# A change to a kernel

A Trainium2 kernel in raw Bass. Each change is traced through the code before it is run; then its result is given, and at the end why.

## The inputs

From the reference program:

~~~python
kernel_name = 'mk_xattn_ffn_d1_seqx_r4_92d52c'
~~~

The reference program's inputs, by name, type and shape:

~~~text
x: float32 [16, 256, 512]
ctx_2048: float32 [16, 256, 512]
L0_ffn_W1: float32 [2048, 512]
L0_ffn_W2: float32 [512, 2048]
~~~

## The kernel

This version passes the check below. Parts that the changes do not touch are left out, as marked.

~~~python
import concourse.bass as bass
from concourse import mybir
from contextlib import ExitStack
B, S, D = 16, 256, 512
HEADS = 8
DH = S // HEADS
F = 2048
P = 128
TILES = B * S // P
TH = P // DH
NC = D // P
UNITS = NC * TH
FC = F // D
FG = F // P
RING = 4
STACK = 16 * 3
EPS = 1e-5
# ... lines 18 to 23 stand in the diff
    def __init__(self, i, b, looped):
        self.i, self.b, self.looped = i, b, looped
    def has(self, off):
        return self.looped or 0 <= RING * self.i + self.b + off < TILES
    def at(self, per_tile, off, more):
        return self.i * (RING * per_tile) + (per_tile * (self.b + off) + more)
    def lap(self, off, each):
        return self.i * each + each * ((self.b + off) // RING + 1)
    def ring(self, off):
        return (self.b + off) % RING
def wait(engine, sem, slot, per_tile, off, more):
    value = slot.at(per_tile, off, more)
    if slot.looped or value > 0:
        engine.wait_ge(sem, value)
def wait_alone(engine, sem, slot, per_tile, off, more, passed):
    wait(engine, sem, slot, per_tile, off, more)
    if slot.looped:
        engine.sem_inc(passed, 1)
def build(nc, x, ctx_in, w1, w2, out):
    f32 = mybir.dt.float32
    f16 = mybir.dt.float16
    ALU = mybir.AluOpType
    ACT = mybir.ActivationFunctionType
    AX = mybir.AxisListType
# ... lines 48 to 51 left out
    w1_v = w1.rearrange("(g p) d -> p g d", p=P)
    w2_v = w2.rearrange("(g p) f -> p g f", p=P)
    stack = ExitStack()
    with stack:
        def sb(name, shape, dt):
            return stack.enter_context(nc.sbuf_tensor(name, shape, dt))
        def pb(name, shape, dt):
            return stack.enter_context(nc.psum_tensor(name, shape, dt))
        def sem(name):
            return stack.enter_context(nc.semaphore(name))
        xs = sb("xs", [P, RING, D], f32)
        xr = sb("xr", [P, 2, D], f32)
        cs = sb("cs", [P, RING, D], f32)
        xn = sb("xn", [P, 2, D], f32)
        qh = sb("qh", [P, 2, D], f16)
        ql = sb("ql", [P, 2, D], f16)
        kh = sb("kh", [P, 2, D], f16)
        kl = sb("kl", [P, 2, D], f16)
# ... lines 70 to 89 stand in the diff
        cparts = sb("cparts", [P, RING, 2, UNITS], f16)
        crow = sb("crow", [2 * UNITS, 2, P], f16)
        bn1 = sb("bn1", [P, RING, 6], f32)
        mv1 = sb("mv1", [P, RING, 2], f32)
        sm1 = sb("sm1", [P, RING, 8], f32)
        bn2 = sb("bn2", [P, RING, 6], f32)
        mv2 = sb("mv2", [P, RING, 2], f32)
        sm2 = sb("sm2", [P, RING, 8], f32)
        hmx = sb("hmx", [P, RING, FC], f32)
        sm3 = sb("sm3", [P, RING, 8], f32)
        wst = sb("wst", [P, 2, 12], f32)
        half = sb("half", [P, 1], f32)
        ones = sb("ones", [P, DH], f32)
        idf = sb("idf", [P, P], f32)
        idh = sb("idh", [P, P], f16)
        NEGMU, VEPS, RSTD, GABS, GALL, GC, INVG, ESC = range(8)
        AM, AMC, RQ, SQ, HZ = range(3, 8)
        HMAX, HS, HR, QS, FO = range(5)
        st = [pb(f"st{k}", [P, D], f32) for k in range(2)]
        mxp = [pb(f"mxp{k}", [P, D], f32) for k in range(2)]
        pv = pb("pv", [P, D], f32)
        dn = pb("dn", [P, D], f32)
        bank_a = pb("bank_a", [P, D], f32)
        bank_b = pb("bank_b", [P, D], f32)
        x_loaded = [sem(f"x_loaded{r}") for r in range(RING)]
        c_loaded = [sem(f"c_loaded{r}") for r in range(RING)]
        xr_loaded = [sem(f"xr_loaded{r}") for r in range(2)]
        k_stacked = [sem(f"k_stacked{r}") for r in range(RING)]
        q_stacked = [sem(f"q_stacked{r}") for r in range(RING)]
        c_stacked = [sem(f"c_stacked{r}") for r in range(RING)]
        y_stored = [sem(f"y_stored{r}") for r in range(2)]
        consts = sem("consts")
        consts0 = sem("consts0")
        passed = sem("passed")
        ln1 = sem("ln1")
        LN1 = 9
        ln1p = sem("ln1p")
        kh_done = sem("kh_done")
        qh_done = sem("qh_done")
        mx_done = sem("mx_done")
        max_done = sem("max_done")
        cpart_done = sem("cpart_done")
        ct_done = sem("ct_done")
        ct_evac = sem("ct_evac")
        vt_done = sem("vt_done")
        vt_evac = sem("vt_evac")
        st_done = sem("st_done")
# ... lines 137 to 144 stand in the diff
        f1_done = sem("f1_done")
        tanh_done = sem("tanh_done")
        gate_done = sem("gate_done")
        hmax = sem("hmax")
        HM = 9
        hq_done = sem("hq_done")
        ht_done = sem("ht_done")
        ht_evac = sem("ht_evac")
        f2_done = sem("f2_done")
        y_done = sem("y_done")
        w_loaded = [sem(f"w_loaded{k}") for k in range(2)]
# ... lines 156 to 163 left out
        def _(sp):
# ... lines 165 to 170 left out
            def run(slot, loads=True):
                if slot.has(2):
# ... lines 173 to 177 left out
                    wait(sp, ln1p, slot, 4, 2, 4)
                    for g, part in enumerate((qh, qh, ql)):
                        sp.dma_start(qs[DH * g:DH * (g + 1), r, :, :], part[:, k, :]).then_inc(q_stacked[r], 16)
                if slot.has(3) and loads:
                    load(slot, 3)
                if slot.has(0):
                    k = slot.ring(0) % 2
                    wait_alone(sp, ln2p, slot, 4, -2, 1, passed)
                    sp.dma_start(xr[:, k, :], x_t[slot.at(1, 0, 0), :, :]).then_inc(xr_loaded[k], 16)
                if slot.has(1):
                    r, k = slot.ring(1), slot.ring(1) % 2
                    wait(sp, ct_evac, slot, 1, 1, 1)
                    sp.dma_start(qs[3 * DH:3 * DH + 2, r, :, :].rearrange("o h m -> o (h m)"), crow[:, k, :]).then_inc(c_stacked[r], 16)
                if slot.has(-2):
                    wait_alone(sp, y_done, slot, 1, -2, 1, passed)
                    sp.dma_start(o_t[slot.at(1, -2, 0), :, :], ys[:, slot.ring(-2) % 2, :]).then_inc(y_stored[slot.ring(-2) % 2], 16)
            for r in range(2):
                sp.sem_inc(y_stored[r], 16)
# ... lines 196 to 206 stand in the diff
            with sp.Fori(0, LOOPS) as i:
                for b in range(2, 2 + RING):
                    run(Slot(i, b, True))
            for s in range(2 + LOOPS * RING, TILES + 2):
# ... lines 211 to 216 stand in the diff
            pool.memset(idh[:, :], 0.0).then_inc(consts0, 1)
            pool.memset(ones[:, :], 1.0).then_inc(consts, 1)
            pool.memset(half[:, :], -0.5).then_inc(consts, 1)
            pool.wait_ge(consts0, 2)
            for m in (idf, idh):
                pool.affine_select(out=m[:, :], in_=m[:, :], compare_op=ALU.not_equal, fill=1.0,
                                   base=0, pattern=[[-1, P]], channel_multiplier=1).then_inc(consts, 1)
# ... lines 224 to 267 stand in the diff
                pool.wait_ge(w_step, WS * k + 1)
                pool.partition_all_reduce(wst[:, k, 5:6], wst[:, k, 4:5], P, REDUCE_ADD).then_inc(w_sum, 1)
# ... lines 270 to 277 left out
        def _(act):
            def exp(slot, u):
                c, h = divmod(u, TH)
# ... lines 281 to 340 stand in the diff
                act.wait_ge(w_loaded[k], 16)
                for q in range(4):
                    if q + 4 * k:
                        act.wait_ge(w_abs, q + 4 * k)
                    act.activation(hu[:, :], wraw[:, q * F:(q + 1) * F], ACT.Abs,
                                   accum_out=wst[:, k, q:q + 1]).then_inc(w_abs, 1)
                for g in range(16):
                    bank = (bank_a, bank_b)[g % 2]
                    act.wait_ge(w_t, 16 * k + g + 1)
                    dst = w1t[:, :, g * P:(g + 1) * P] if k == 0 else w2t[:, g, :].rearrange("p (c t) -> p c t", t=P)
                    act.activation(dst, bank[:, :].rearrange("p (c t) -> p c t", t=P), ACT.Copy, bias=-MAGIC).then_inc(w_evac, 1)
# ... lines 352 to 355 left out
                    run(Slot(i, b, True))
            for s in range(30, TILES + 2):
# ... lines 358 to 445 stand in the diff
                sm = sm3[:, r, :]
                hz = sm2[:, r, HZ:HZ + 1]
                wait(dve, hmax, slot, HM, off, 4)
                dve.tensor_reduce(out=sm[:, HMAX:HMAX + 1], in_=hmx[:, r, :], axis=AX.X, op=ALU.max).then_inc(hmax, 1)
                wait(dve, hmax, slot, HM, off, 5)
                dve.tensor_scalar(sm[:, HS:HS + 1], sm[:, HMAX:HMAX + 1], hz, 1e-5, ALU.mult, ALU.max).then_inc(hmax, 1)
                wait(dve, hmax, slot, HM, off, 6)
                dve.reciprocal(sm[:, HR:HR + 1], sm[:, HS:HS + 1]).then_inc(hmax, 1)
# ... lines 454 to 493 stand in the diff
                n = [WS * k]
                def step(ins):
                    n[0] += 1
                    ins.then_inc(w_step, 1)
                dve.wait_ge(w_abs, 4 * (k + 1))
                w = wst[:, k, :]
                step(dve.tensor_reduce(out=w[:, 4:5], in_=w[:, 0:4], axis=AX.X, op=ALU.add))
                dve.wait_ge(w_sum, k + 1)
                step(dve.tensor_scalar(w[:, 6:7], w[:, 5:6], 1.0 / (F * D), 1e-5, ALU.mult, ALU.max))
                dve.wait_ge(w_step, n[0])
# ... lines 504 to 512 stand in the diff
            with dve.Fori(0, 7) as i:
                for b in range(2, 2 + RING):
# ... lines 515 to 518 left out
        def _(pe):
            pe.wait_ge(consts, 5)
            def scores(slot, u):
                c, h = divmod(u, TH)
                r = slot.ring(0)
                if u == 0:
                    pe.wait_ge(c_stacked[r], slot.lap(0, 16))
# ... lines 526 to 631 stand in the diff
                pe.wait_ge(w_step, WS * k + 6)
                for g in range(16):
                    n = 16 * k + g
                    bank = (bank_a, bank_b)[g % 2]
# ... lines 636 to 643 stand in the diff
            run(Slot(0, 1, False))
            with pe.Fori(0, 7) as i:
# ... lines 646 to 649 left out
def kernel(x, ctx_2048, L0_ffn_W1, L0_ffn_W2):
# ... lines 651 to 655 left out
    for name, a in (("x", x), ("ctx", ctx_2048), ("w1", L0_ffn_W1), ("w2", L0_ffn_W2)):
        arrays[name] = np.ascontiguousarray(a)
        args.append(nc.dram_tensor(name, a.shape, mybir.dt.from_np(arrays[name].dtype), kind="ExternalInput").ap())
    args.append(nc.dram_tensor("out", x.shape, mybir.dt.float32, kind="ExternalOutput").ap())
    build(nc, *args)
    return run_bass_kernel_spmd(nc, [arrays], core_ids=[0]).results[0]["out"]
~~~

## The check

Each version is built for the chip and then run in the instruction-level simulator with its race detector on. The run must end, and the outputs must be finite and agree with the reference within bounds. A version can fail by a data race, a semaphore race, a deadlock, NaN or inf, wrong values, a read of memory that it has not written, or a refusal by the build. The simulator fills memory that was never written with NaN and refuses most reads of bytes that still belong to an earlier tile. The race detector takes semaphore waits and drains, with what follows from them, as order. Queue order serves between TensorE's matmuls and transposes, except in the row-tile case below; on another engine it does not order a compute instruction's write after an earlier compute instruction's read, whatever the distance. It also counts as data races, when nothing orders them, two engines on one PSUM bank and 32-partition quadrant, reads included; two matmuls from different row tiles of one tiling mode into one bank and quadrant; and two Pool instructions in which different Q7 cores both read or both write the same 16 partitions, the cores being counted from each operand's start partition. A wait on an engine's compute instruction covers its earlier compute instructions. Most reads of SBUF or PSUM bytes last written under another tensor's name are refused, padding included.

## Change 1, to the kernel above

~~~diff
--- before.py
+++ after.py
@@ -18,6 +18,19 @@
 MAGIC = 12582912.0
 LEVELS = 127.0
 SCALE = DH ** -0.5
+PLAN = dict(
+    prepare=[-31], all_reduce=[-31], rstd=[-30], xn=[-30], key_scale=[-29], kh=[-28], qh=[-28], kl=[-27], ql=[-27],
+    maxima=list(range(-22, -6)),
+    vt=[-8], vt_evac=[-8], cparts=[-6], ct=[-5], ct_evac=[-5],
+    values=[5, 9, 13, 17], sums=[5, 6, 7, 8, 13, 14, 15, 16], denominators=[11, 19],
+    pv_evac=[18], invert=[20], attend=[21], residual=[22], norm2=[23], norm2b=[24], rstd2=[24], xn2=[24],
+    scale2=[26], quantise=[27], xqt=[28], xqt_evac=[28],
+    first=[29, 30, 31, 32], tanh=[29, 30, 31, 32], gate=[30, 31, 32, 33], hidden_max=[30, 31, 32, 33],
+    hidden_scale=[34], hidden_quantise=[35, 36, 37, 38], ht=[36, 37, 38, 39], ht_evac=[36, 37, 38, 39],
+    second=[37, 38, 39, 40], finish=[41],
+)
+def due(u, step):
+    return [(-(at // UNITS), n) for n, at in enumerate(PLAN[step]) if at % UNITS == u]
 REDUCE_MAX = bass.bass_isa.ReduceOp.max
 REDUCE_ADD = bass.bass_isa.ReduceOp.add
 class Slot:
@@ -70,20 +83,21 @@
         ks = sb("ks", [P, RING, TH, D], f16)
         qs = sb("qs", [P, RING, TH, D], f16)
         vt = sb("vt", [P, 2, NC, P], f32)
-        probs = sb("probs", [P, 2, TH, D], f32)
+        probs = sb("probs", [P, NC, TH, D], f32)
         pvs = sb("pvs", [P, 2, D], f32)
-        dns = sb("dns", [P, 2, D], f32)
+        dspread = sb("dspread", [P, D // DH, DH], f32)
+        rspread = sb("rspread", [P, D // DH], f32)
         rden = sb("rden", [P, D], f32)
         att = sb("att", [P, 2, D], f32)
         x1 = sb("x1", [P, RING, D], f32)
         xn2 = sb("xn2", [P, D], f32)
-        xqm = sb("xqm", [P, D], f32)
+        xqm = sb("xqm", [P, 2, D], f32)
         xqt = sb("xqt", [P, NC, P], f16)
         th = sb("th", [P, 2, D], f32)
         hu = sb("hu", [P, F], f32)
         hqt = sb("hqt", [P, FG, P], f16)
         ys = sb("ys", [P, 2, D], f32)
-        wraw = sb("wraw", [P, F * D // P], f32)
+        wraw = probs[:, :, :, :].rearrange("p c h m -> p (c h m)")
         w1t = sb("w1t", [P, NC, F], f16)
         w2t = sb("w2t", [P, FG, D], f16)
         mx = sb("mx", [P, RING, UNITS], f32)
@@ -137,8 +151,10 @@
         exp_done = sem("exp_done")
         pv_done = sem("pv_done")
         pv_evac = sem("pv_evac")
+        sum_done = sem("sum_done")
+        dn_done = sem("dn_done")
         ln2 = sem("ln2")
-        LN2 = 14
+        LN2 = 13
         ln2p = sem("ln2p")
         xqt_done = sem("xqt_done")
         xqt_evac = sem("xqt_evac")
@@ -196,11 +212,11 @@
             first = Slot(0, -3, False)
             load(first, 3)
             load(first, 4)
-            sp.dma_start(wraw[:, :].rearrange("p (g d) -> p g d", d=D), w1_v).then_inc(w_loaded[0], 16)
+            sp.dma_start(wraw.rearrange("p (g d) -> p g d", d=D), w1_v).then_inc(w_loaded[0], 16)
             run(Slot(0, -2, False), loads=False)
             run(Slot(0, -1, False))
             sp.wait_ge(w_t, 16)
-            sp.dma_start(wraw[:, :].rearrange("p (g f) -> p g f", f=F), w2_v).then_inc(w_loaded[1], 16)
+            sp.dma_start(wraw.rearrange("p (g f) -> p g f", f=F), w2_v).then_inc(w_loaded[1], 16)
             run(Slot(0, 0, False))
             run(Slot(0, 1, False))
             LOOPS = 6
@@ -211,6 +227,22 @@
                 run(Slot(LOOPS, s - LOOPS * RING, False))
             for r in range(2):
                 sp.wait_ge(y_stored[r], 16 * (TILES // 2 + 1))
+        def uses(*steps):
+            return sorted((PLAN[step][n], sem, per_tile, m) for step, n, sem, per_tile, m in steps)
+        BANK_A = uses(*[("ht", g, ht_evac, FC, g + 1) for g in range(FC)], ("vt", 0, vt_evac, 1, 1),
+                      ("ct", 0, ct_evac, 1, 1), ("xqt", 0, xqt_evac, 1, 1),
+                      ("first", 1, gate_done, FC, 2), ("first", 3, gate_done, FC, 4))
+        BANK_B = uses(("first", 0, gate_done, FC, 1), ("first", 2, gate_done, FC, 3), ("second", 0, y_done, 1, 1))
+        def bank_free(engine, users, slot, off, at):
+            before = []
+            for place, done, per_tile, m in users:
+                laps = (at - place - 1) // UNITS
+                before.append((place + UNITS * laps, laps, done, per_tile, m))
+            for back in range(3):
+                for place, laps, done, per_tile, m in sorted(before, key=lambda x: -x[0]):
+                    if slot.has(off + laps - back):
+                        wait(engine, done, slot, per_tile, off + laps - back, m)
+                        return
         @block.gpsimd
         def _(pool):
             pool.memset(idf[:, :], 0.0).then_inc(consts0, 1)
@@ -224,44 +256,74 @@
             pool.wait_ge(consts, 4)
             pool.memset(ks[3 * DH:P, :, :, :], -1.0).then_inc(consts, 1)
             pool.wait_ge(consts, 5)
+            def all_reduce(slot, off):
+                sm = sm1[:, slot.ring(off), :]
+                wait_alone(pool, ln1, slot, LN1, off, 2, passed)
+                pool.partition_all_reduce(sm[:, GALL:GALL + 1], sm[:, GABS:GABS + 1], P, REDUCE_MAX).then_inc(ln1p, 1)
+            def rstd(slot, off):
+                sm = sm1[:, slot.ring(off), :]
+                wait_alone(pool, ln1, slot, LN1, off, 5, passed)
+                pool.tensor_tensor(sm[:, RSTD:RSTD + 1], sm[:, VEPS:VEPS + 1], half[:, :], ALU.pow).then_inc(ln1p, 1)
+            def normalise(slot, off):
+                r, k = slot.ring(off), slot.ring(off) % 2
+                sm = sm1[:, r, :]
+                wait_alone(pool, ln1p, slot, 4, off, 2, passed)
+                wait_alone(pool, qh_done, slot, 1, off - 2, 1, passed)
+                pool.tensor_scalar(xn[:, k, :], xs[:, r, :], sm[:, NEGMU:NEGMU + 1], sm[:, RSTD:RSTD + 1],
+                                   ALU.add, ALU.mult).then_inc(ln1p, 1)
+            def query_low(slot, off):
+                k = slot.ring(off) % 2
+                wait_alone(pool, qh_done, slot, 1, off, 1, passed)
+                if slot.has(off - 2):
+                    pool.wait_ge(q_stacked[slot.ring(off - 2)], slot.lap(off - 2, STACK))
+                pool.tensor_tensor(ql[:, k, :], xn[:, k, :], qh[:, k, :], ALU.subtract).then_inc(ln1p, 1)
+            def pair_sum(slot, off, n):
+                pair, h = divmod(n, TH)
+                if h == 0:
+                    wait_alone(pool, pv_done, slot, NC, off, 2 * pair + 1, passed)
+                wait(pool, exp_done, slot, UNITS, off, TH * (2 * pair + 1) + h + 1)
+                pool.tensor_tensor(probs[:, 2 * pair, h, :], probs[:, 2 * pair, h, :], probs[:, 2 * pair + 1, h, :],
+                                   ALU.add).then_inc(sum_done, 1)
+            def residual(slot, off):
+                r = slot.ring(off)
+                wait_alone(pool, ln2, slot, LN2, off, 4, passed)
+                pool.wait_ge(xr_loaded[r % 2], slot.i * 32 + 16 * ((slot.b + off) // 2 + 1))
+                pool.tensor_tensor(x1[:, r, :], att[:, r % 2, :], xr[:, r % 2, :], ALU.add).then_inc(ln2p, 1)
+            def rstd2(slot, off):
+                sm = sm2[:, slot.ring(off), :]
+                wait(pool, ln2, slot, LN2, off, 8)
+                pool.tensor_tensor(sm[:, RSTD:RSTD + 1], sm[:, VEPS:VEPS + 1], half[:, :], ALU.pow).then_inc(ln2p, 1)
+            def normalise2(slot, off):
+                r = slot.ring(off)
+                sm = sm2[:, r, :]
+                wait_alone(pool, ln2p, slot, 4, off, 2, passed)
+                pool.tensor_scalar(xn2[:, :], x1[:, r, :], sm[:, NEGMU:NEGMU + 1], sm[:, RSTD:RSTD + 1],
+                                   ALU.add, ALU.mult).then_inc(ln2p, 1)
+            def quantise(slot, off):
+                r = slot.ring(off)
+                wait_alone(pool, ln2, slot, LN2, off, 12, passed)
+                pool.tensor_scalar(xqm[:, r % 2, :], xn2[:, :], sm2[:, r, SQ:SQ + 1], MAGIC, ALU.mult, ALU.add).then_inc(ln2p, 1)
+            def hidden_quantise(slot, off, g):
+                if g == 0:
+                    wait_alone(pool, hmax, slot, HM, off, 8, passed)
+                pool.tensor_scalar(hu[:, g * D:(g + 1) * D], hu[:, g * D:(g + 1) * D], sm3[:, slot.ring(off), QS:QS + 1], MAGIC,
+                                   ALU.mult, ALU.add).then_inc(hq_done, 1)
             def run(slot):
-                if slot.has(2):
-                    r, k = slot.ring(2), slot.ring(2) % 2
-                    sm = sm1[:, r, :]
-                    wait_alone(pool, ln1, slot, LN1, 2, 2, passed)
-                    pool.partition_all_reduce(sm[:, GALL:GALL + 1], sm[:, GABS:GABS + 1], P, REDUCE_MAX).then_inc(ln1p, 1)
-                    wait(pool, ln1, slot, LN1, 2, 5)
-                    pool.tensor_tensor(sm[:, RSTD:RSTD + 1], sm[:, VEPS:VEPS + 1], half[:, :], ALU.pow).then_inc(ln1p, 1)
-                    wait(pool, ln1p, slot, 4, 2, 2)
-                    wait_alone(pool, qh_done, slot, 1, 0, 1, passed)
-                    pool.tensor_scalar(xn[:, k, :], xs[:, r, :], sm[:, NEGMU:NEGMU + 1], sm[:, RSTD:RSTD + 1],
-                                       ALU.add, ALU.mult).then_inc(ln1p, 1)
-                if slot.has(-2):
-                    r = slot.ring(-2)
-                    wait_alone(pool, hmax, slot, HM, -2, 8, passed)
-                    for g in range(FC):
-                        pool.tensor_scalar(hu[:, g * D:(g + 1) * D], hu[:, g * D:(g + 1) * D], sm3[:, r, QS:QS + 1], MAGIC,
-                                           ALU.mult, ALU.add).then_inc(hq_done, 1)
-                if slot.has(2):
-                    r, k = slot.ring(2), slot.ring(2) % 2
-                    wait(pool, qh_done, slot, 1, 2, 1)
-                    if slot.looped or slot.has(0):
-                        pool.wait_ge(q_stacked[slot.ring(0)], slot.lap(0, STACK))
-                    pool.tensor_tensor(ql[:, k, :], xn[:, k, :], qh[:, k, :], ALU.subtract).then_inc(ln1p, 1)
-                if slot.has(-1):
-                    r = slot.ring(-1)
-                    sm = sm2[:, r, :]
-                    wait(pool, ln2, slot, LN2, -1, 5)
-                    pool.wait_ge(xr_loaded[r % 2], slot.i * 32 + 16 * ((slot.b - 1) // 2 + 1))
-                    pool.tensor_tensor(x1[:, r, :], att[:, r % 2, :], xr[:, r % 2, :], ALU.add).then_inc(ln2p, 1)
-                    wait(pool, ln2, slot, LN2, -1, 9)
-                    pool.tensor_tensor(sm[:, RSTD:RSTD + 1], sm[:, VEPS:VEPS + 1], half[:, :], ALU.pow).then_inc(ln2p, 1)
-                    wait_alone(pool, ln2p, slot, 4, -1, 2, passed)
-                    pool.tensor_scalar(xn2[:, :], x1[:, r, :], sm[:, NEGMU:NEGMU + 1], sm[:, RSTD:RSTD + 1],
-                                       ALU.add, ALU.mult).then_inc(ln2p, 1)
-                    wait(pool, ln2, slot, LN2, -1, 13)
-                    wait_alone(pool, xqt_done, slot, 1, -2, 1, passed)
-                    pool.tensor_scalar(xqm[:, :], xn2[:, :], sm[:, SQ:SQ + 1], MAGIC, ALU.mult, ALU.add).then_inc(ln2p, 1)
+                def each(step, do, numbered=False):
+                    for off, n in due(u, step):
+                        if slot.has(off):
+                            do(slot, off, n) if numbered else do(slot, off)
+                for u in range(UNITS):
+                    each("residual", residual)
+                    each("rstd2", rstd2)
+                    each("xn2", normalise2)
+                    each("quantise", quantise)
+                    each("hidden_quantise", hidden_quantise, True)
+                    each("all_reduce", all_reduce)
+                    each("rstd", rstd)
+                    each("xn", normalise)
+                    each("ql", query_low)
+                    each("sums", pair_sum, True)
             run(Slot(0, -2, False))
             run(Slot(0, -1, False))
             for k in range(2):
@@ -281,60 +343,66 @@
                 r = slot.ring(0)
                 if u == 0:
                     wait(act, ln1, slot, LN1, 0, 8)
-                if h == 0:
-                    wait(act, pv_done, slot, NC, 0, c - 1)
+                if u % (2 * TH) == 0:
+                    wait(act, dn_done, slot, 2, -1, c // 2 + 1)
                 wait(act, st_done, slot, UNITS, 0, u + 1)
-                act.activation(probs[:, c % 2, h, :], st[u % 2][:, :], ACT.Exp, scale=sm1[:, r, ESC:ESC + 1]).then_inc(exp_done, 1)
+                act.activation(probs[:, c, h, :], st[u % 2][:, :], ACT.Exp, scale=sm1[:, r, ESC:ESC + 1]).then_inc(exp_done, 1)
+            def values_evac(slot, off):
+                wait(act, pv_done, slot, NC, off, NC)
+                act.copy(pvs[:, slot.ring(off) % 2, :], pv[:, :]).then_inc(pv_evac, 1)
+            def key_high(slot, off):
+                r, k = slot.ring(off), slot.ring(off) % 2
+                if slot.has(off - 2):
+                    act.wait_ge(k_stacked[slot.ring(off - 2)], slot.lap(off - 2, STACK))
+                wait(act, ln1, slot, LN1, off, 7)
+                act.activation(kh[:, k, :], cs[:, r, :], ACT.Copy, scale=sm1[:, r, INVG:INVG + 1]).then_inc(kh_done, 1)
+            def query_high(slot, off):
+                k = slot.ring(off) % 2
+                if slot.has(off - 2):
+                    act.wait_ge(q_stacked[slot.ring(off - 2)], slot.lap(off - 2, STACK))
+                wait(act, ln1p, slot, 4, off, 3)
+                act.copy(qh[:, k, :], xn[:, k, :]).then_inc(qh_done, 1)
+            def hidden_evac(slot, off, g):
+                wait(act, ht_done, slot, FC, off, g + 1)
+                act.activation(hqt[:, NC * g:NC * (g + 1), :], bank_a[:, :].rearrange("p (c t) -> p c t", t=P),
+                               ACT.Copy, bias=-MAGIC).then_inc(ht_evac, 1)
+            def values_t_evac(slot, off):
+                wait(act, vt_done, slot, 1, off, 1)
+                wait(act, pv_done, slot, NC, off - 2, NC)
+                act.copy(vt[:, slot.ring(off) % 2, :, :], bank_a[:, :].rearrange("p (c t) -> p c t", t=P)).then_inc(vt_evac, 1)
+            def maxima_evac(slot, off):
+                wait(act, ct_done, slot, 1, off, 1)
+                if slot.has(off - 2):
+                    act.wait_ge(c_stacked[slot.ring(off - 2)], slot.lap(off - 2, 16))
+                act.copy(crow[:, slot.ring(off) % 2, :], bank_a[0:2 * UNITS, 0:P // 2].bitcast(f16)).then_inc(ct_evac, 1)
+            def tokens_evac(slot, off):
+                wait(act, xqt_done, slot, 1, off, 1)
+                act.activation(xqt[:, :, :], bank_a[:, :].rearrange("p (c t) -> p c t", t=P),
+                               ACT.Copy, bias=-MAGIC).then_inc(xqt_evac, 1)
+            def tanh(slot, off, fc):
+                bank = (bank_b, bank_a)[fc % 2]
+                wait(act, f1_done, slot, FC, off, fc + 1)
+                wait(act, gate_done, slot, FC, off, fc - 1)
+                if fc == 0:
+                    wait(act, ln2, slot, LN2, off, 13)
+                act.activation(th[:, fc % 2, :], bank[:, :], ACT.Tanh,
+                               scale=sm2[:, slot.ring(off), HZ:HZ + 1]).then_inc(tanh_done, 1)
             def run(slot):
+                def each(step, do, numbered=False):
+                    for off, n in due(u, step):
+                        if slot.has(off):
+                            do(slot, off, n) if numbered else do(slot, off)
                 for u in range(UNITS):
                     if slot.has(0):
                         exp(slot, u)
-                    if slot.has(-1) and u == 2:
-                        k = slot.ring(-1) % 2
-                        wait(act, pv_done, slot, NC, -1, NC)
-                        act.copy(pvs[:, k, :], pv[:, :]).then_inc(pv_evac, 1)
-                        act.copy(dns[:, k, :], dn[:, :]).then_inc(pv_evac, 1)
-                    if slot.has(2) and u == 3:
-                        r, k = slot.ring(2), slot.ring(2) % 2
-                        if slot.has(0):
-                            act.wait_ge(k_stacked[slot.ring(0)], slot.lap(0, STACK))
-                        wait(act, ln1, slot, LN1, 2, 7)
-                        act.activation(kh[:, k, :], cs[:, r, :], ACT.Copy, scale=sm1[:, r, INVG:INVG + 1]).then_inc(kh_done, 1)
-                    if slot.has(2) and u == 4:
-                        k = slot.ring(2) % 2
-                        if slot.has(0):
-                            act.wait_ge(q_stacked[slot.ring(0)], slot.lap(0, STACK))
-                        wait(act, ln1p, slot, 4, 2, 3)
-                        act.copy(qh[:, k, :], xn[:, k, :]).then_inc(qh_done, 1)
-                    if slot.has(-2) and 3 <= u < 3 + FC:
-                        g = u - 3
-                        wait(act, ht_done, slot, FC, -2, g + 1)
-                        act.activation(hqt[:, NC * g:NC * (g + 1), :], bank_a[:, :].rearrange("p (c t) -> p c t", t=P),
-                                       ACT.Copy, bias=-MAGIC).then_inc(ht_evac, 1)
-                    if slot.has(1) and u == 7:
-                        k = slot.ring(1) % 2
-                        wait(act, vt_done, slot, 1, 1, 1)
-                        wait(act, pv_done, slot, NC, -1, NC)
-                        act.copy(vt[:, k, :, :], bank_a[:, :].rearrange("p (c t) -> p c t", t=P)).then_inc(vt_evac, 1)
-                    if slot.has(1) and u == 9:
-                        k = slot.ring(1) % 2
-                        wait(act, ct_done, slot, 1, 1, 1)
-                        if slot.has(-1):
-                            act.wait_ge(c_stacked[slot.ring(-1)], slot.lap(-1, 16))
-                        act.copy(crow[:, k, :], bank_a[0:2 * UNITS, 0:P // 2].bitcast(f16)).then_inc(ct_evac, 1)
-                    if slot.has(-1) and u == 10:
-                        wait(act, xqt_done, slot, 1, -1, 1)
-                        act.activation(xqt[:, :, :], bank_a[:, :].rearrange("p (c t) -> p c t", t=P),
-                                       ACT.Copy, bias=-MAGIC).then_inc(xqt_evac, 1)
-                    if slot.has(-1) and 11 <= u < 11 + FC:
-                        fc = u - 11
-                        bank = (bank_b, bank_a)[fc % 2]
-                        wait(act, f1_done, slot, FC, -1, fc + 1)
-                        wait(act, gate_done, slot, FC, -1, fc - 1)
-                        if fc == 0:
-                            wait(act, ln2, slot, LN2, -1, 14)
-                        act.activation(th[:, fc % 2, :], bank[:, :], ACT.Tanh,
-                                       scale=sm2[:, slot.ring(-1), HZ:HZ + 1]).then_inc(tanh_done, 1)
+                    each("pv_evac", values_evac)
+                    each("ct_evac", maxima_evac)
+                    each("kh", key_high)
+                    each("qh", query_high)
+                    each("ht_evac", hidden_evac, True)
+                    each("vt_evac", values_t_evac)
+                    each("xqt_evac", tokens_evac)
+                    each("tanh", tanh, True)
             run(Slot(0, -2, False))
             run(Slot(0, -1, False))
             for k in range(2):
@@ -358,88 +426,87 @@
                 run(Slot(7, s - 28, False))
         @block.vector
         def _(dve):
-            def prepare(slot):
-                r = slot.ring(2)
+            def prepare(slot, off):
+                r = slot.ring(off)
                 sm = sm1[:, r, :]
-                dve.wait_ge(x_loaded[r], slot.lap(2, 16))
+                dve.wait_ge(c_loaded[r], slot.lap(off, 16))
+                dve.wait_ge(x_loaded[r], slot.lap(off, 16))
                 dve.bn_stats(bn1[:, r, :], xs[:, r, :]).then_inc(ln1, 1)
-                dve.wait_ge(c_loaded[r], slot.lap(2, 16))
                 dve.tensor_reduce(out=sm[:, GABS:GABS + 1], in_=cs[:, r, :], axis=AX.X, op=ALU.max,
                                   apply_absolute_value=True).then_inc(ln1, 1)
-                wait_alone(dve, ln1, slot, LN1, 2, 1, passed)
+                wait_alone(dve, ln1, slot, LN1, off, 1, passed)
                 dve.bn_aggr(mv1[:, r, :], bn1[:, r, :]).then_inc(ln1, 1)
-                wait(dve, ln1, slot, LN1, 2, 3)
+                wait(dve, ln1, slot, LN1, off, 3)
                 dve.tensor_scalar(sm[:, NEGMU:NEGMU + 1], mv1[:, r, 0:1], -1.0, None, ALU.mult).then_inc(ln1, 1)
                 dve.tensor_scalar(sm[:, VEPS:VEPS + 1], mv1[:, r, 1:2], EPS, None, ALU.add).then_inc(ln1, 1)
-            def key_scale(slot):
-                r = slot.ring(2)
-                sm = sm1[:, r, :]
-                wait(dve, ln1p, slot, 4, 2, 1)
+            def key_scale(slot, off):
+                sm = sm1[:, slot.ring(off), :]
+                wait(dve, ln1p, slot, 4, off, 1)
                 dve.tensor_scalar(sm[:, GC:GC + 1], sm[:, GALL:GALL + 1], 1e-30, None, ALU.max).then_inc(ln1, 1)
-                wait(dve, ln1, slot, LN1, 2, 6)
+                wait(dve, ln1, slot, LN1, off, 6)
                 dve.reciprocal(sm[:, INVG:INVG + 1], sm[:, GC:GC + 1]).then_inc(ln1, 1)
                 dve.tensor_scalar(sm[:, ESC:ESC + 1], sm[:, GC:GC + 1], SCALE, None, ALU.mult).then_inc(ln1, 1)
-            def key_low(slot):
-                r, k = slot.ring(2), slot.ring(2) % 2
-                wait(dve, kh_done, slot, 1, 2, 1)
+            def key_low(slot, off):
+                r, k = slot.ring(off), slot.ring(off) % 2
+                wait(dve, kh_done, slot, 1, off, 1)
                 dve.scalar_tensor_tensor(out=kl[:, k, :], in0=cs[:, r, :], scalar=sm1[:, r, INVG:INVG + 1],
                                          in1=kh[:, k, :], op0=ALU.mult, op1=ALU.subtract).then_inc(ln1, 1)
-            def maximum(slot, u):
-                off, m = (1, u + 8) if u < 8 else (2, u - 8)
-                if not slot.has(off):
-                    return
+            def maximum(slot, off, m):
+                c, h = divmod(m, TH)
                 wait(dve, mx_done, slot, UNITS, off, m + 1)
-                c, h = divmod(m, TH)
-                dve.reduce_max(mx[:, slot.ring(off), NC * h + c:NC * h + c + 1], mxp[u % 2][:, :], axis=AX.X).then_inc(max_done, 1)
-            def maximum_parts(slot):
-                r = slot.ring(1)
-                wait(dve, max_done, slot, UNITS, 1, UNITS)
+                dve.reduce_max(mx[:, slot.ring(off), NC * h + c:NC * h + c + 1], mxp[m % 2][:, :], axis=AX.X).then_inc(max_done, 1)
+            def maximum_parts(slot, off):
+                r = slot.ring(off)
+                wait(dve, max_done, slot, UNITS, off, UNITS)
                 dve.tensor_copy(cparts[:, r, 0, :], mx[:, r, :]).then_inc(cpart_done, 1)
-                wait(dve, cpart_done, slot, 2, 1, 1)
+                wait(dve, cpart_done, slot, 2, off, 1)
                 dve.tensor_tensor(cparts[:, r, 1, :], mx[:, r, :], cparts[:, r, 0, :], ALU.subtract).then_inc(cpart_done, 1)
-            def invert(slot, q):
-                k = slot.ring(-1) % 2
-                w = slice(q * P, (q + 1) * P)
-                wait(dve, pv_evac, slot, 2, -1, 2)
-                dve.reciprocal(rden[:, w], dns[:, k, w]).then_inc(ln2, 1)
-            def attend(slot):
-                k = slot.ring(-1) % 2
-                wait(dve, ln2, slot, LN2, -1, 4)
+            def invert(slot, off):
+                wait(dve, dn_done, slot, 2, off, 2)
+                dve.transpose(dspread[:, :, :].rearrange("p a b -> p (a b)"), dn[:, :]).then_inc(ln2, 1)
+                wait(dve, ln2, slot, LN2, off, 1)
+                dve.reciprocal(rspread[:, :], dspread[:, :, 0]).then_inc(ln2, 1)
+                wait(dve, ln2, slot, LN2, off, 2)
+                dve.transpose(rden[:, :], rspread[:, :].unsqueeze(2).to_broadcast([P, D // DH, DH])).then_inc(ln2, 1)
+            def attend(slot, off):
+                k = slot.ring(off) % 2
+                wait(dve, pv_evac, slot, 1, off, 1)
+                wait(dve, ln2, slot, LN2, off, 3)
                 dve.tensor_tensor(att[:, k, :], pvs[:, k, :], rden[:, :], ALU.mult).then_inc(ln2, 1)
-            def norm2(slot):
-                r = slot.ring(-1)
+            def norm2(slot, off):
+                r = slot.ring(off)
+                wait(dve, ln2p, slot, 4, off, 1)
+                dve.bn_stats(bn2[:, r, :], x1[:, r, :]).then_inc(ln2, 1)
+            def norm2b(slot, off):
+                r = slot.ring(off)
                 sm = sm2[:, r, :]
-                wait(dve, ln2p, slot, 4, -1, 1)
-                dve.bn_stats(bn2[:, r, :], x1[:, r, :]).then_inc(ln2, 1)
-                wait_alone(dve, ln2, slot, LN2, -1, 6, passed)
+                wait_alone(dve, ln2, slot, LN2, off, 5, passed)
                 dve.bn_aggr(mv2[:, r, :], bn2[:, r, :]).then_inc(ln2, 1)
-                wait(dve, ln2, slot, LN2, -1, 7)
+                wait(dve, ln2, slot, LN2, off, 6)
                 dve.tensor_scalar(sm[:, NEGMU:NEGMU + 1], mv2[:, r, 0:1], -1.0, None, ALU.mult).then_inc(ln2, 1)
                 dve.tensor_scalar(sm[:, VEPS:VEPS + 1], mv2[:, r, 1:2], EPS, None, ALU.add).then_inc(ln2, 1)
-            def scale2(slot):
-                r = slot.ring(-1)
+            def scale2(slot, off):
+                r = slot.ring(off)
                 sm = sm2[:, r, :]
-                wait(dve, ln2p, slot, 4, -1, 3)
+                wait(dve, ln2p, slot, 4, off, 3)
                 dve.tensor_reduce(out=sm[:, AM:AM + 1], in_=xn2[:, :], axis=AX.X, op=ALU.max,
                                   apply_absolute_value=True).then_inc(ln2, 1)
-                wait(dve, ln2, slot, LN2, -1, 10)
+                wait(dve, ln2, slot, LN2, off, 9)
                 dve.tensor_scalar(sm[:, AMC:AMC + 1], sm[:, AM:AM + 1], 1e-5, None, ALU.max).then_inc(ln2, 1)
-                wait(dve, ln2, slot, LN2, -1, 11)
+                wait(dve, ln2, slot, LN2, off, 10)
                 dve.reciprocal(sm[:, RQ:RQ + 1], sm[:, AMC:AMC + 1]).then_inc(ln2, 1)
-                wait(dve, ln2, slot, LN2, -1, 12)
+                wait(dve, ln2, slot, LN2, off, 11)
                 dve.tensor_scalar(sm[:, SQ:SQ + 1], sm[:, RQ:RQ + 1], LEVELS, None, ALU.mult).then_inc(ln2, 1)
                 dve.tensor_scalar(sm[:, HZ:HZ + 1], sm[:, AMC:AMC + 1], wst[:, 0, 8:9], None, ALU.mult).then_inc(ln2, 1)
-            def gate(slot, fc):
-                r = slot.ring(-1)
+            def gate(slot, off, fc):
                 bank = (bank_b, bank_a)[fc % 2]
                 w = slice(fc * D, (fc + 1) * D)
-                wait(dve, tanh_done, slot, FC, -1, fc + 1)
-                wait(dve, ht_done, slot, FC, -2, fc + 1)
+                wait(dve, tanh_done, slot, FC, off, fc + 1)
                 dve.scalar_tensor_tensor(out=hu[:, w], in0=th[:, fc % 2, :], scalar=1.0, in1=bank[:, :],
                                          op0=ALU.add, op1=ALU.mult).then_inc(gate_done, 1)
-            def hidden_max(slot, fc):
-                wait(dve, gate_done, slot, FC, -1, fc + 1)
-                dve.tensor_reduce(out=hmx[:, slot.ring(-1), fc:fc + 1], in_=hu[:, fc * D:(fc + 1) * D], axis=AX.X, op=ALU.max,
+            def hidden_max(slot, off, fc):
+                wait(dve, gate_done, slot, FC, off, fc + 1)
+                dve.tensor_reduce(out=hmx[:, slot.ring(off), fc:fc + 1], in_=hu[:, fc * D:(fc + 1) * D], axis=AX.X, op=ALU.max,
                                   apply_absolute_value=True).then_inc(hmax, 1)
             def hidden_scale(slot, off):
                 r = slot.ring(off)
@@ -454,40 +521,32 @@
                 wait(dve, hmax, slot, HM, off, 7)
                 dve.tensor_scalar(sm[:, QS:QS + 1], sm[:, HR:HR + 1], LEVELS, hz, ALU.mult, ALU.mult).then_inc(hmax, 1)
                 dve.tensor_scalar(sm[:, FO:FO + 1], sm[:, HS:HS + 1], wst[:, 1, 8:9], None, ALU.mult).then_inc(hmax, 1)
-            def finish(slot):
-                r, k = slot.ring(-2), slot.ring(-2) % 2
-                wait(dve, f2_done, slot, FC, -2, FC)
-                wait(dve, hmax, slot, HM, -2, 9)
-                dve.wait_ge(y_stored[k], slot.i * 32 + 16 * ((slot.b - 2) // 2 + 1))
+            def finish(slot, off):
+                r, k = slot.ring(off), slot.ring(off) % 2
+                wait(dve, f2_done, slot, FC, off, FC)
+                dve.wait_ge(y_stored[k], slot.i * 32 + 16 * ((slot.b + off) // 2 + 1))
                 dve.scalar_tensor_tensor(out=ys[:, k, :], in0=bank_b[:, :], scalar=sm3[:, r, FO:FO + 1],
                                          in1=x1[:, r, :], op0=ALU.mult, op1=ALU.add).then_inc(y_done, 1)
             def run(slot):
+                def each(step, do, numbered=False):
+                    for off, n in due(u, step):
+                        if slot.has(off):
+                            do(slot, off, n) if numbered else do(slot, off)
                 for u in range(UNITS):
-                    maximum(slot, u)
-                    if u == 0 and slot.has(-2):
-                        hidden_scale(slot, -2)
-                    if u == 0 and slot.has(2):
-                        prepare(slot)
-                    if u == 1 and slot.has(2):
-                        key_scale(slot)
-                    if u in (3, 4) and slot.has(-1):
-                        invert(slot, 2 * (u - 3))
-                        invert(slot, 2 * (u - 3) + 1)
-                    if u == 4 and slot.has(2):
-                        key_low(slot)
-                    if u == 5 and slot.has(-1):
-                        attend(slot)
-                    if u == 7 and slot.has(-1):
-                        norm2(slot)
-                    if u == 8 and slot.has(1):
-                        maximum_parts(slot)
-                    if u == 8 and slot.has(-2):
-                        finish(slot)
-                    if u == 9 and slot.has(-1):
-                        scale2(slot)
-                    if 12 <= u < 12 + FC and slot.has(-1):
-                        gate(slot, u - 12)
-                        hidden_max(slot, u - 12)
+                    each("maxima", maximum, True)
+                    each("cparts", maximum_parts)
+                    each("hidden_scale", hidden_scale)
+                    each("norm2b", norm2b)
+                    each("scale2", scale2)
+                    each("finish", finish)
+                    each("gate", gate, True)
+                    each("invert", invert)
+                    each("attend", attend)
+                    each("norm2", norm2)
+                    each("hidden_max", hidden_max, True)
+                    each("key_scale", key_scale)
+                    each("kl", key_low)
+                    each("prepare", prepare)
             run(Slot(0, -2, False))
             run(Slot(0, -1, False))
             for k in range(2):
@@ -504,9 +563,9 @@
                 step(dve.reciprocal(w[:, 7:8], w[:, 6:7]))
                 step(dve.tensor_scalar(w[:, 8:9], w[:, 6:7], (0.5 if k == 0 else 1.0) / LEVELS, None, ALU.mult))
                 dve.wait_ge(w_step, n[0])
-                step(dve.tensor_scalar(wraw[:, :], wraw[:, :], w[:, 7:8], 1.0, ALU.mult, ALU.min))
+                step(dve.tensor_scalar(wraw, wraw, w[:, 7:8], 1.0, ALU.mult, ALU.min))
                 dve.wait_ge(w_step, n[0])
-                step(dve.tensor_scalar(wraw[:, :], wraw[:, :], -1.0, MAGIC, ALU.max, ALU.add))
+                step(dve.tensor_scalar(wraw, wraw, -1.0, MAGIC, ALU.max, ALU.add))
                 dve.memset(w[:, 9:10], 0.0).then_inc(w_step, 1)
             run(Slot(0, 0, False))
             run(Slot(0, 1, False))
@@ -526,106 +585,90 @@
                 wait(pe, exp_done, slot, UNITS, 0, u - 1)
                 pe.matmul(st[u % 2][:, :], ks[0:3 * DH + 2, r, h, c * P:(c + 1) * P], qs[0:3 * DH + 2, r, h, :],
                           start=True, stop=True).then_inc(st_done, 1)
-            def maxima(slot, u):
-                off, m = (1, u + 8) if u < 8 else (2, u - 8)
-                if not slot.has(off):
-                    return
+            def maxima(slot, off, m):
                 c, h = divmod(m, TH)
                 r = slot.ring(off)
                 if m == 0:
                     pe.wait_ge(k_stacked[r], slot.lap(off, STACK))
                     pe.wait_ge(q_stacked[r], slot.lap(off, STACK))
                 wait(pe, max_done, slot, UNITS, off, m - 1)
-                pe.matmul(mxp[u % 2][:, :], qs[0:3 * DH, r, h, c * P:(c + 1) * P], ks[0:3 * DH, r, h, :],
+                pe.matmul(mxp[m % 2][:, :], qs[0:3 * DH, r, h, c * P:(c + 1) * P], ks[0:3 * DH, r, h, :],
                           start=True, stop=True).then_inc(mx_done, 1)
             def values(slot, off, c):
                 k = slot.ring(off) % 2
                 wait(pe, exp_done, slot, UNITS, off, TH * (c + 1))
                 if c == 0:
                     wait(pe, vt_evac, slot, 1, off, 1)
-                    wait(pe, pv_evac, slot, 2, off, 0)
+                    wait(pe, pv_evac, slot, 1, off, 0)
                 for h in range(TH):
-                    pe.matmul(pv[DH * h:DH * (h + 1), :], vt[:, k, c, h:P:TH], probs[:, c % 2, h, :],
-                              start=(c == 0), stop=(c == NC - 1), skip_group_check=True)
-                for h in range(TH):
-                    last = pe.matmul(dn[DH * h:DH * (h + 1), :], ones[:, :], probs[:, c % 2, h, :],
+                    last = pe.matmul(pv[DH * h:DH * (h + 1), :], vt[:, k, c, h:P:TH], probs[:, c, h, :],
                                      start=(c == 0), stop=(c == NC - 1), skip_group_check=True)
                 last.then_inc(pv_done, 1)
-            def hidden_transpose(slot, g):
-                wait(pe, hq_done, slot, FC, -2, g + 1)
-                if g == 0:
-                    wait(pe, gate_done, slot, FC, -2, FC)
-                else:
-                    wait(pe, ht_evac, slot, FC, -2, g)
+            def denominators(slot, off, pair):
+                wait(pe, sum_done, slot, 2 * TH, off, TH * (pair + 1))
+                if pair == 0:
+                    wait(pe, ln2, slot, LN2, off - 1, 1)
+                for h in range(TH):
+                    last = pe.matmul(dn[DH * h:DH * (h + 1), :], ones[:, :], probs[:, 2 * pair, h, :],
+                                     start=(pair == 0), stop=(pair == 1), skip_group_check=True)
+                last.then_inc(dn_done, 1)
+            def hidden_transpose(slot, off, g):
+                wait(pe, hq_done, slot, FC, off, g + 1)
+                bank_free(pe, BANK_A, slot, off, PLAN["ht"][g])
                 for j in range(NC):
                     last = pe.transpose(bank_a[:, j * P:(j + 1) * P], hu[:, (NC * g + j) * P:(NC * g + j + 1) * P], idf[:, :])
                 last.then_inc(ht_done, 1)
-            def second(slot, g):
-                wait(pe, ht_evac, slot, FC, -2, g + 1)
+            def second(slot, off, g):
+                wait(pe, ht_evac, slot, FC, off, g + 1)
+                if g == 0:
+                    bank_free(pe, BANK_B, slot, off, PLAN["second"][0])
                 for j in range(NC):
                     f = NC * g + j
                     last = pe.matmul(bank_b[:, :], hqt[:, f, :], w2t[:, f, :], start=(f == 0), stop=(f == FG - 1))
                 last.then_inc(f2_done, 1)
-            def values_transpose(slot):
-                r = slot.ring(1)
-                pe.wait_ge(c_loaded[r], slot.lap(1, 16))
-                if slot.has(-2):
-                    wait(pe, ht_evac, slot, FC, -2, FC)
-                elif slot.has(0):
-                    wait(pe, ct_evac, slot, 1, 0, 1)
-                if slot.has(-1) and not slot.has(-2):
-                    wait(pe, xqt_evac, slot, 1, -2, 1)
+            def values_transpose(slot, off):
+                r = slot.ring(off)
+                pe.wait_ge(c_loaded[r], slot.lap(off, 16))
+                bank_free(pe, BANK_A, slot, off, PLAN["vt"][0])
                 for j in range(NC):
                     last = pe.transpose(bank_a[:, j * P:(j + 1) * P], cs[:, r, j * P:(j + 1) * P], idf[:, :])
                 last.then_inc(vt_done, 1)
-            def maxima_transpose(slot):
-                wait(pe, cpart_done, slot, 2, 1, 2)
-                wait(pe, vt_evac, slot, 1, 1, 1)
-                pe.transpose(bank_a[0:2 * UNITS, 0:P // 2].bitcast(f16), cparts[:, slot.ring(1), :, :].rearrange("p a b -> p (a b)"),
+            def maxima_transpose(slot, off):
+                wait(pe, cpart_done, slot, 2, off, 2)
+                bank_free(pe, BANK_A, slot, off, PLAN["ct"][0])
+                pe.transpose(bank_a[0:2 * UNITS, 0:P // 2].bitcast(f16), cparts[:, slot.ring(off), :, :].rearrange("p a b -> p (a b)"),
                              idh[:, :]).then_inc(ct_done, 1)
-            def tokens_transpose(slot):
-                wait(pe, ln2p, slot, 4, -1, 4)
-                if slot.has(1):
-                    wait(pe, ct_evac, slot, 1, 1, 1)
-                elif slot.has(-2):
-                    wait(pe, ht_evac, slot, FC, -2, FC)
+            def tokens_transpose(slot, off):
+                wait(pe, ln2p, slot, 4, off, 4)
+                bank_free(pe, BANK_A, slot, off, PLAN["xqt"][0])
                 for j in range(NC):
-                    last = pe.transpose(bank_a[:, j * P:(j + 1) * P], xqm[:, j * P:(j + 1) * P], idf[:, :])
+                    last = pe.transpose(bank_a[:, j * P:(j + 1) * P], xqm[:, slot.ring(off) % 2, j * P:(j + 1) * P], idf[:, :])
                 last.then_inc(xqt_done, 1)
-            def first(slot, fc):
-                bank = (bank_b, bank_a)[fc % 2]
+            def first(slot, off, fc):
+                bank, users = ((bank_b, BANK_B), (bank_a, BANK_A))[fc % 2]
                 if fc == 0:
-                    wait(pe, xqt_evac, slot, 1, -1, 1)
-                    if slot.has(-2):
-                        wait(pe, y_done, slot, 1, -2, 1)
-                if fc >= 2:
-                    wait(pe, gate_done, slot, FC, -1, fc - 1)
+                    wait(pe, xqt_evac, slot, 1, off, 1)
+                bank_free(pe, users, slot, off, PLAN["first"][fc])
                 for j in range(NC):
                     last = pe.matmul(bank[:, :], xqt[:, j, :], w1t[:, j, fc * D:(fc + 1) * D], start=(j == 0), stop=(j == NC - 1))
                 last.then_inc(f1_done, 1)
             def run(slot):
+                def each(step, do, numbered=False):
+                    for off, n in due(u, step):
+                        if slot.has(off):
+                            do(slot, off, n) if numbered else do(slot, off)
                 for u in range(UNITS):
                     if slot.has(0):
                         scores(slot, u)
-                    maxima(slot, u)
-                    if u == 1 and slot.has(-1):
-                        values(slot, -1, NC - 1)
-                    if u in (5, 9, 13) and slot.has(0):
-                        values(slot, 0, (u - 5) // 4)
-                    if slot.has(-2):
-                        if 3 <= u < 3 + FC:
-                            hidden_transpose(slot, u - 3)
-                        if 4 <= u < 4 + FC:
-                            second(slot, u - 4)
-                    if u == 7 and slot.has(1):
-                        values_transpose(slot)
-                    if u == 9 and slot.has(1):
-                        maxima_transpose(slot)
-                    if slot.has(-1):
-                        if u == 10:
-                            tokens_transpose(slot)
-                        if 11 <= u < 11 + FC:
-                            first(slot, u - 11)
+                    each("maxima", maxima, True)
+                    each("values", values, True)
+                    each("denominators", denominators, True)
+                    each("ct", maxima_transpose)
+                    each("ht", hidden_transpose, True)
+                    each("second", second, True)
+                    each("vt", values_transpose)
+                    each("xqt", tokens_transpose)
+                    each("first", first, True)
             run(Slot(0, -2, False))
             run(Slot(0, -1, False))
             for k in range(2):
@@ -636,8 +679,8 @@
                     if n >= 2:
                         pe.wait_ge(w_evac, n - 1)
                     for j in range(NC):
-                        src = wraw[:, g * D + j * P:g * D + (j + 1) * P] if k == 0 else wraw[:, j * F + g * P:j * F + (g + 1) * P]
-                        last = pe.transpose(bank[:, j * P:(j + 1) * P], src, idf[:, :])
+                        at = g * D + j * P if k == 0 else j * F + g * P
+                        last = pe.transpose(bank[:, j * P:(j + 1) * P], wraw[:, at:at + P], idf[:, :])
                     last.then_inc(w_t, 1)
             pe.wait_ge(w_evac, 32)
             run(Slot(0, 0, False))
~~~

### Trace

**Step 1, the hunks in order.**
- PLAN and `due`: each step gets a place; `at // UNITS` gives the tile offset and `at % UNITS` the unit. DH = 32, TH = 4, UNITS = 16, FC = 4, TILES = 32.
- Buffers: `probs` grows to [P, 4, 4, 512] f32; `wraw` becomes a view of it; `dns` goes; `dspread`, `rspread` arrive; `xqm` doubles.
- Semaphores: `sum_done`, `dn_done` arrive; LN2 goes from 14 to 13.
- SP: `wraw` indexing only.
- `bank_free` with BANK_A, BANK_B replaces hand-picked waits.
- Pool: steps by plan, `pair_sum` added, the `xqt_done` wait dropped.
- ACT: `exp` waits on `dn_done`; one `pv_evac` increment per tile.
- DVE: `invert` by two transposes; `gate` loses its `ht_done` wait; `finish` loses its `hmax` wait.
- PE: `denominators` split from `values`; bank waits through `bank_free`; weight transposes read the new view.

**Step 2, `wraw` over `probs`.** Per partition, 4·4·512 = 8192 elements, and F·D/P = 8192. Could `exp` of tile 0 overwrite weights still being read? ACT evacuates all 32 groups behind `act.wait_ge(w_t, 16 * k + g + 1)` before it reaches Slot 0, so PE's reads are finished. DVE's rewriting precedes those reads through `w_step`. Both names are one tensor, so there is no foreign-name read. Total SBUF shrinks: +16 KiB for `probs`, −32 KiB for `wraw`, small changes elsewhere.

**Step 3, `probs` reuse.** `pair_sum` n = 0 writes `probs[:, 0, 0]` after `pv_done` ≥ 4t+1 (`values` c = 0 has read it) and `exp_done` ≥ 16t+5 (c = 1, h = 0 is written). n = 4 needs 4t+3 and 16t+13. `exp` of tile t+1 at u = 0 waits `dn_done` ≥ 2t+1: that denominator waited `sum_done` ≥ 8t+4, and on PE it follows `values` c = 0 and c = 1 (places 5 and 9 against 11). At u = 8 the wait is 2t+2, with place 19 after 17. For tile 0 the values are −1 and 0, and no wait is emitted. All readers are covered.

**Step 4, `dn`, `pv`, `pvs`.** `denominators` pair 0 starts a fresh group after ln2 ≥ 13(t−1)+1, DVE's transpose of the old contents. Its four outputs are column tiles in different quadrants. Is `pvs[:, k]` overwritten before `attend(t-2)` reads it? `values` c = 3 at place 17 follows pair 0 at 11, whose ln2 wait names tile t−1's first transpose, after `attend(t-2)` on DVE. `pv_done` therefore carries that order to ACT. Closed.

**Step 5, `invert` arithmetic.** Each 32-row block of `dn` holds identical rows. The first transpose gives `dspread[32q+i, a, j] = den_q[32a+i]`; column 0 is inverted; the second, from a zero-step broadcast, gives `rden[32q+i, 32a+j] = 1/den_q[32a+j]`. The skill's VectorE page describes the transpose as 32×32 blocks, which agrees. The reads are fp32 from PSUM and the writes go to SBUF, both open to VectorE. Whether the builder accepts a [P, 16, 32] input beside a [P, 512] output cannot be settled from the lines. The waits ln2 1, 2, 3 separate the chained instructions. `rden`'s earlier read in `attend` is covered, because `norm2` waited `ln2p`, and that residual waited ln2 4.

**Step 6, LN2 counts.** invert 1–3, attend 4, `bn_stats` 5, aggregate 6, NEGMU 7, VEPS 8, AM 9, AMC 10, RQ 11, SQ 12, HZ 13. `rstd2` waits 8, `quantise` 12, `tanh` 13. Places 20 to 26 span less than 16, so tiles do not interleave. `ln2p` is 1 to 4 at 22, 24, 24, 27. Consistent.

**Step 7, `bank_free`.** Bank A in one tile's frame: xqt 28, first 30 and 32, ht 36 to 39, with another tile's vt at 24 or 40 and ct at 27 or 43. For vt at −8, the latest user is ht 39 with laps −3, place −9, so tile t−3's `ht_evac` m = 4. For xqt, ct has laps 2, place 27. At tile 31 that ct does not exist; the scan falls back to ht at 23, laps −1. Tile 0's vt finds no earlier user, and tile 1's finds tile 0's ct at −21. Bank B: `first` 0 waits `y_done(t-1)` (place 21), `first` 2 waits gate 1, `second` waits gate 3. Every choice names the last reader.

**Step 8, dropped waits on `hu` and `xqm`.** `gate(t)` waits `tanh_done`, hence `f1_done(t)`, and PE issued `first(t)` at 29 after ht(t−1) at 20 to 23; matmuls complete in program order. `xqm[:, t%2]` was read by xqt(t−2); ln2 12 of tile t carries `dn_done(t)`, later on PE. Both removals are covered.

**Step 9, `finish`.** It reads `scalar=sm3[:, r, FO:FO + 1]`, the ninth `hmax` increment, written by DVE itself in `hidden_scale`. The removed line was `wait(dve, hmax, slot, HM, -2, 9)`. Does `f2_done` imply it? `f2_done` follows `second`, `ht_evac`, `ht_done`, `hq_done`, and Pool's `wait_alone(pool, hmax, slot, HM, off, 8, passed)`. That covers QS, increment 8. FO is issued after it and is not covered.

Does something between help? In a middle slot, `hidden_scale` is at u = 2 and `finish` at u = 9; `key_scale` at u = 3 waits ln1 6 and `invert` at u = 4 waits ln2 1, both DVE completions later than FO. Those cover it. Slot 32 still has `invert` for tile 31.

Slot 33: has(2), has(1), has(0) and has(-1) are false. DVE runs gate 2 and 3 with their maxima at u = 0 and 1, `hidden_scale` at u = 2, then `finish` of tile 31. FO's `tensor_scalar` is the instruction directly before. The remaining waits are `f2_done` ≥ 128 and `y_stored[1]` ≥ 256, the latter met by tile 29's store. Neither reaches `hmax` 288.

So the last tile's FO write and its read as a pointer scalar are joined by DVE queue order only. The skill's VectorE page warns that the pipeline drain does not make a same-engine read-after-write safe, and its measured case is a [P, 1] result used as the next op's scalar. The detector accepts queue order between TensorE's matmuls and transposes (the row-tile case apart), not here.

**Step 10, liveness.** `denominators` 0 at u = 11 needs DVE's u = 4; `first` 0 at u = 13 needs `finish` at u = 9; xqt at u = 12 needs `quantise` at u = 11, which needs `scale2` at u = 10. Each wait points to an earlier place or to an engine that can reach it, so no cycle shows.

**Step 11, weighing.** The unordered FO access in slot 33 is present on every schedule and is the only broken order found. The transpose's shape check is a lesser, undecided risk. The forecast is a data race on `sm3` between `hidden_scale` and `finish` of tile 31; values would likely be right if it were not reported.

Verdict before the run: it fails with a data race (chance of passing: 27 in 100).

### Result

The version failed with a data race.

~~~text
RaceCondition: Single-core race (core 0)
READ(sm3) without proper synchronization with prior op WRITE(sm3) which is DVE instruction #1741, but this READ is only synchronized with DVE instructions through #1740.
Prior Instruction I-3076 : DVE TensorScalarPtr out=[dt.float32@sm3_set+28:[[32, 128], [1, 1]]] in=[dt.float32@sm3_set+25:[[32, 128], [1, 1]], dt.float32@wst_set+20:[[24, 128], [1, 1]]] op0=AluOpType.mult reverse0=False op1=AluOpType.bypass reverse1=False apply_transpose=False is_tensor_scalar_addr=False is_scalar_tensor_tensor=False is_tensor_tensor_scan=False negate_second_output=False  update:S[hmax]++1
Current Instruction I-3079 : DVE TensorScalarPtr wait:S[y_stored1]>=256 out=[dt.float32@ys_set+512:[[1024, 128], [1, 512]]] in=[dt.float32@bank_b_set:[[512, 128], [1, 512]], dt.float32@sm3_set+28:[[32, 128], [1, 1]], dt.float32@x1_set+1536:[[2048, 128], [1, 512]]] op0=AluOpType.mult reverse0=False op1=AluOpType.add reverse1=False apply_transpose=False is_tensor_scalar_addr=False is_scalar_tensor_tensor=True is_tensor_tensor_scan=False negate_second_output=False  update:S[y_done]++1
~~~

## Trying a fix

Step 9 found this fault: #1741 writes `sm3` at +28, ring 3's FO, and increments `hmax`; I-3079 reads it for tile 31, covered only through #1740. A repair must restore `finish`'s wait for the ninth `hmax` increment, the line whose removal set it off.

~~~diff
--- before.py
+++ after.py
@@ -525,4 +525,5 @@
                 r, k = slot.ring(off), slot.ring(off) % 2
                 wait(dve, f2_done, slot, FC, off, FC)
+                wait(dve, hmax, slot, HM, off, 9)
                 dve.wait_ge(y_stored[k], slot.i * 32 + 16 * ((slot.b + off) // 2 + 1))
                 dve.scalar_tensor_tensor(out=ys[:, k, :], in0=bank_b[:, :], scalar=sm3[:, r, FO:FO + 1],
~~~

The wait covers FO before `finish` reads it. Four `hidden_max` and five `hidden_scale` increments make nine; for tile 31 the count is 288. All nine stand earlier in DVE's queue, and the next tile's increments come after the wait, so neither deadlock nor semaphore race should follow. The reported read is in the last tile's last DVE step, which leaves little unchecked order; wrong values, perhaps from the new transposes, are the remaining risk. Chance of passing: 90 in 100.

The patched version passed the check.

The run confirms the restored wait in the simulator; the patched version was not run on a chip. The patch cures the fault: `finish` now waits for the write of its own scalar. It takes back the removal of that one wait and repeats order that earlier slots already had. Another place, not run: issue FO before QS in `hidden_scale` and let Pool wait for `hmax` 9, so that `f2_done` carries FO. The "must" of the try is therefore too strong: any wait that covers FO's write before `finish` reads it would serve.

## Why change 1 failed

The check's rule decides: queue order serves between TensorE's matmuls and transposes (the row-tile case apart), not between DVE's compute instructions, so a DVE read of a DVE result needs a semaphore wait or a drain, direct or through a chain, that covers the write. Before the change `wait(dve, hmax, slot, HM, -2, 9)` gave that order in every slot, the drain slots included.

On a chip the result is unclear. The VectorE page says DRAIN does not make a same-engine read-after-write safe, and measured a stale `[P,1]` scalar in back-to-back ops; here the `f2_done` chain lies between and would likely give FO time to land, though no wait covers its write (not run).

The trace in hindsight. The forecast was right, and step 9 decided it. Step 5 left open whether the builder takes the [P, 16, 32] broadcast beside a [P, 512] output; the version was built and run, and the patched version passed, so that doubt is settled for build and simulator. Step 5's "The reads are fp32 from PSUM" holds for the first transpose alone: the second reads `rspread`, which is in SBUF. The pass also bears out the conclusions of steps 2, 7, 8 and 10 for the check. Step 11's remark that values "would likely be right" without a report was not run.

To carry over. When a wait on an engine's own earlier result is dropped because a longer semaphore chain seems to imply it, find the exact increment the chain starts from and compare it with the one the operand needs. Repeat this in the last drain slots, where the neighbouring steps that supplied the order no longer run.
